# A change to a kernel

A Trainium2 kernel in Tile for eight cores. Each change is traced through the code before it is run; then its result is given, and at the end why.

## The inputs

From the reference program:

~~~python
kernel_name = 'mk_adaln_d1_jaxref_r8_6d157e'
~~~

The reference program's inputs, by name, type and shape, before any split over the cores:

~~~text
L0_attn_x: bfloat16 [2, 1024, 128]
L0_attn_Wk: bfloat16 [128, 128]
L0_attn_Wq: bfloat16 [128, 128]
L0_attn_Wv: bfloat16 [128, 128]
L0_attn_Wo: bfloat16 [128, 128]
L0_attn_bo: bfloat16 [128]
L0_attn_kln_w: bfloat16 [8]
L0_attn_kln_b: bfloat16 [8]
L0_attn_qln_w: bfloat16 [8]
L0_attn_qln_b: bfloat16 [8]
L0_ffn_router_w: bfloat16 [128, 8]
L0_ffn_w1: bfloat16 [8, 128, 512]
L0_ffn_b1: bfloat16 [8, 512]
L0_ffn_w2: bfloat16 [8, 512, 128]
L0_ffn_b2: bfloat16 [8, 128]
L0_c: bfloat16 [2, 128]
L0_wmod: bfloat16 [128, 768]
~~~

## The kernel

This version passes the check below.

~~~python
import numpy as np
import ml_dtypes
import concourse.bass as bass
import concourse.tile as tile
from concourse import mybir
from concourse.kernels.custom_comms.mesh import tile_mesh_allgather_device
F32 = mybir.dt.float32
BF = mybir.dt.bfloat16
U32 = mybir.dt.uint32
ACT = mybir.ActivationFunctionType
OP = mybir.AluOpType
AX = mybir.AxisListType
ENG = mybir.EngineType
GROUPS = [list(range(8))]
P = 128
EPS = 1e-5
ACT_EXPERTS = ((7,), (0, 2, 4))
def input_shard_spec():
    return {
        "L0_attn_x": ("core_a", None, None),
        "L0_c": ("core_a", None),
    }
def _const_table():
    p = np.arange(P)
    ident = np.eye(P)
    cen = ident - (p[:, None] // 8 == p[None, :] // 8) / 8.0
    blk8 = (p[:, None] // 8 == p[None, :] // 8) / 8.0
    strict = (p[:, None] < p[None, :]) * 1.0
    hm = (p[:, None] // 8 == np.arange(16)[None, :]) * 1.0
    io = np.broadcast_to(np.arange(8.0)[None, :], (P, 8))
    sel = np.array([[0.0 if q % 8 in s else 1.0 for s in ACT_EXPERTS] for q in p])
    return np.concatenate([ident, cen, blk8, strict, hm, io, sel], 1).astype(ml_dtypes.bfloat16)
def _core_table():
    out = np.zeros((8, P, 56))
    k = np.arange(P)
    m = np.arange(32)
    for pid in range(8):
        b, j = pid // 4, pid % 4
        out[pid, :, :32] = np.where(k[:, None] <= 4 * m[None, :] + j, 3.0e38, 0.0)
        for r in range(8):
            rb, rj = r // 4, r % 4
            out[pid, :, 32 + r] = rb == b
            out[pid, :, 40 + r] = rb == b and rj <= j
            out[pid, :, 48 + r] = rb < b
    return out.astype(ml_dtypes.bfloat16)
def kernel(tc: tile.TileContext, ins: dict, outs: list) -> None:
    nc = tc.nc
    x = ins["L0_attn_x"]
    out = outs[0]
    pid = nc.partition_id()
    j = pid % 4
    ctab = nc.inline_tensor(_const_table(), name="ctab")
    ptab = nc.inline_tensor(_core_table(), name="ptab")
    with (
        tc.tile_pool(name="cst", bufs=1) as cst,
        tc.tile_pool(name="wk", bufs=2) as wk,
        tc.tile_pool(name="pp", bufs=4) as pp,
        tc.tile_pool(name="sc", bufs=2, space=bass.MemoryType.PSUM) as scp,
        tc.tile_pool(name="nd", bufs=1, space=bass.MemoryType.PSUM) as ndp,
        tc.tile_pool(name="yp", bufs=1, space=bass.MemoryType.PSUM) as ypp,
        tc.tile_pool(name="mm", bufs=2, space=bass.MemoryType.PSUM) as mmp,
    ):
        xa = cst.tile([P, 8, P], BF, name="xa")
        x3 = x[0].rearrange("(k p) d -> p k d", p=P)
        cT = cst.tile([P, 1], BF, name="cT")
        ct = cst.tile([P, 4 * P + 26], BF, name="ct")
        wmod = cst.tile([P, 6 * P], BF, name="wmod")
        wkq = cst.tile([P, 2, P], BF, name="wkq")
        wv = cst.tile([P, P], BF, name="wv")
        nc.sync.dma_start(xa[:, 0:2, :], x3[:, 0:2, :])
        nc.scalar.dma_start(xa[:, 2:4, :], x3[:, 2:4, :])
        nc.scalar.dma_start(cT[:], ins["L0_c"][:, :].rearrange("a d -> d a"))
        nc.sync.dma_start(ct[:], ctab[:, :])
        nc.sync.dma_start(wmod[:, 0 : 2 * P], ins["L0_wmod"][:, 0 : 2 * P])
        nc.sync.dma_start(wkq[:, 0, :], ins["L0_attn_Wk"][:, :])
        nc.sync.dma_start(wkq[:, 1, :], ins["L0_attn_Wq"][:, :])
        nc.sync.dma_start(xa[:, 4:8, :], x3[:, 4:8, :])
        nc.sync.dma_start(wv[:], ins["L0_attn_Wv"][:, :])
        nc.sync.dma_start(wmod[:, 2 * P : 6 * P], ins["L0_wmod"][:, 2 * P : 6 * P])
        ident = ct[:, 0:P]
        cen = ct[:, P : 2 * P]
        blk8 = ct[:, 2 * P : 3 * P]
        strict = ct[:, 3 * P : 4 * P]
        hmask = ct[:, 4 * P : 4 * P + 16]
        eidx = ct[:, 4 * P + 16 : 4 * P + 24]
        esel = ct[0:8, 4 * P + 24 : 4 * P + 26]
        lnw = cst.tile([P, 4], BF, name="lnw")
        for i, n in enumerate(["L0_attn_kln_w", "L0_attn_qln_w", "L0_attn_qln_b"]):
            src = ins[n][:]
            nc.gpsimd.dma_start(
                lnw[:, i : i + 1],
                bass.AP(tensor=src.tensor, offset=src.offset, ap=[[0, 16], [1, 8], [1, 1]]),
            )
        pt = cst.tile([P, 56], BF, name="pt")
        nc.sync.dma_start(pt[:], ptab[bass.ds(pid, 1), :, :].rearrange("a p f -> (a p) f"))
        cmask = pt[:, 0:32]
        wo = cst.tile([P, P], BF, name="wo")
        nc.sync.dma_start(wo[:], ins["L0_attn_Wo"][:, :])
        bo = cst.tile([P, P], BF, name="bo")
        nc.sync.dma_start(bo[:], ins["L0_attn_bo"][:].partition_broadcast(P))
        xq = cst.tile([P, 2, P], BF, name="xq")
        nc.sync.dma_start(
            xq[:].unsqueeze(2),
            x[0].rearrange("(q p j) d -> p q j d", q=2, j=4)[:, :, bass.ds(j, 1), :],
        )
        rw = cst.tile([P, 8], BF, name="rw")
        nc.sync.dma_start(rw[:], ins["L0_ffn_router_w"][:, :])
        b1n = cst.tile([8, 512], BF, name="b1n")
        nc.sync.dma_start(b1n[:], ins["L0_ffn_b1"][:, :])
        b2t = cst.tile([8, P], BF, name="b2t")
        nc.sync.dma_start(b2t[:], ins["L0_ffn_b2"][:, :])
        w1 = cst.tile([P, 8, 512], BF, name="w1")
        w2 = cst.tile([P, 8, 4, P], BF, name="w2")
        for e in range(0, 8, 2):
            nc.sync.dma_start(w1[:, e : e + 2, :], ins["L0_ffn_w1"][e : e + 2].rearrange("e d f -> d e f"))
            nc.sync.dma_start(
                w2[:, e : e + 2], ins["L0_ffn_w2"][e : e + 2].rearrange("e (p t) d -> p e t d", t=4)
            )
        w1v = w1[:].rearrange("p e (f t) -> p e t f", t=4)
        order = tc.manual_schedule(engines={ENG.PE, ENG.Activation, ENG.DVE, ENG.Pool})
        order.__enter__()
        nc.scalar.preload_act_table_set("natural_log_exp_and_others")
        wz = cst.tile([P, 512], BF, name="wz")
        nc.vector.memset(wz[:], 0.0)
        def warm(k, n=512):
            wp = ypp.tile([P, 512], F32, tag="yp", name="wp")
            for _ in range(k):
                nc.tensor.matmul(wp[:, 0:n], wz[:, 0:P], wz[:, 0:n], start=True, stop=True)
        epsc = cst.tile([P, 1], F32, name="epsc")
        nc.vector.memset(epsc[:], EPS)
        c01 = cst.tile([P, 2, 2], F32, name="c01")
        nc.vector.memset(c01[:, :, 0:1], 0.0)
        nc.vector.memset(c01[:, :, 1:2], 1.0)
        vx = cst.tile([P, 8, 16, 9], BF, name="vx")
        nc.vector.memset(vx[:, :, :, 8:9], 1.0)
        pbd = cst.tile([P, 3, 2, 8, P], BF, name="pbd")
        for i in range(3):
            nc.vector.memset(pbd[:, i, :, :, 0 : 32 * (i + 1)], 0.0)
        ones = cst.tile([P, P], BF, name="ones")
        nc.gpsimd.memset(ones[:], 1.0)
        hmx = cst.tile([P, 16, P], BF, name="hmx")
        for hh in range(2):
            nc.gpsimd.tensor_copy(
                hmx[:, 8 * hh : 8 * hh + 8], hmask[:, 8 * hh : 8 * hh + 8].unsqueeze(2).to_broadcast([P, 8, P])
            )
        qsc = cst.tile([P, 2], F32, name="qsc")
        kws = wk.tile([P, 1], F32, name="kws")
        nc.gpsimd.tensor_scalar(kws[:], lnw[:, 0:1], 8.0 ** -0.5, None, OP.mult)
        nc.gpsimd.tensor_tensor(qsc[:], lnw[:, 1:3], kws[:].to_broadcast([P, 2]), OP.mult)
        es = cst.tile([8, 2], F32, name="es")
        idf = cst.tile([P, P], F32, name="idf")
        nc.gpsimd.tensor_copy(es[:], esel)
        nc.gpsimd.tensor_copy(idf[:], ident)
        st = wk.tile([P, 8, 6], F32, name="st")
        mv = wk.tile([P, 8, 2], F32, name="mv")
        rs = wk.tile([P, 8], F32, name="rs")
        xn = cst.tile([P, 8, P], BF, name="xn")
        hT = cst.tile([P, 8, P], BF, name="hT")
        def ln_stats(hf):
            for kt in range(4 * hf, 4 * hf + 4):
                nc.vector.bn_stats(st[:, kt, :], xa[:, kt, :])
            for kt in range(4 * hf, 4 * hf + 4):
                nc.vector.bn_aggr(mv[:, kt, :], st[:, kt, :])
        def ln_rs(hf):
            ks = slice(4 * hf, 4 * hf + 4)
            nc.scalar.activation(rs[:, ks], mv[:, ks, 1], ACT.Ln, bias=epsc[:])
            nc.scalar.activation(rs[:, ks], rs[:, ks], ACT.Exp, scale=-0.5)
        def ln_xn(eng, kt):
            eng.tensor_scalar(
                xn[:, kt, :], xa[:, kt, :], mv[:, kt, 0:1], rs[:, kt : kt + 1], OP.subtract, OP.mult
            )
        def ln_tp(kt, tp):
            nc.tensor.transpose(tp[:, kt % 4, :], xn[:, kt, :], ident)
        def ln_h(k0, k1, tp):
            nc.vector.tensor_scalar(
                hT[:, k0:k1, :], tp[:, k0 % 4 : k0 % 4 + k1 - k0, :], mc[:, 1:2], mc[:, 0:1], OP.mult, OP.add
            )
        se = wk.tile([P, 1], F32, name="se")
        sil = cst.tile([P, 1], BF, name="sil")
        mc = cst.tile([P, 4], F32, name="mc")
        def modulation(g):
            modc = mmp.tile([P, 2], F32, tag="mm", name="modc")
            for n in range(2):
                i = 3 * g + n
                nc.tensor.matmul(modc[:, n : n + 1], wmod[:, i * P : (i + 1) * P], sil[:], start=True, stop=True)
            nc.vector.tensor_tensor(mc[:, 2 * g : 2 * g + 2], modc[:], c01[:, 0, :], OP.add)
        gg = cst.tile([P, 2, P], F32, name="gg")
        wog = cst.tile([P, P], BF, name="wog")
        xqg = cst.tile([P, 2, P], F32, name="xqg")
        silb = cst.tile([P, P], BF, name="silb")
        grow = {}
        def gates_mm(g):
            grow[g] = mmp.tile([P, P], F32, tag="mm", name="modr")
            nc.tensor.matmul(grow[g][:], silb[:], wmod[:, (2 + 3 * g) * P : (3 + 3 * g) * P], start=True, stop=True)
        def gates(g):
            mr = wk.tile([P, P], F32, name="mr")
            nc.vector.tensor_copy(mr[:], grow[g][:])
            sg = wk.tile([P, P], F32, name="sg")
            ab = wk.tile([P, P], F32, name="ab")
            nc.gpsimd.tensor_scalar(sg[:], mr[:], 0.0, 2.0, OP.is_ge, OP.mult)
            nc.gpsimd.tensor_scalar(sg[:], sg[:], -1.0, None, OP.add)
            nc.gpsimd.tensor_tensor(ab[:], sg[:], mr[:], OP.mult)
            nc.gpsimd.tensor_scalar(ab[:], ab[:], 0.25, None, OP.max)
            nc.gpsimd.tensor_tensor(gg[:, g, :], sg[:], ab[:], OP.mult)
            if g == 0:
                nc.gpsimd.tensor_tensor(wog[:], wo[:], gg[:, 0, :], OP.mult)
                bog = wk.tile([P, P], F32, name="bog")
                nc.gpsimd.tensor_tensor(bog[:], bo[:], gg[:, 0, :], OP.mult)
                for qt in range(2):
                    nc.gpsimd.tensor_tensor(xqg[:, qt, :], xq[:, qt, :], bog[:], OP.add)
        wT = cst.tile([P, 2, P], BF, name="wT")
        wc = cst.tile([P, 2, P], BF, name="wc")
        kT = cst.tile([P, 8, P], BF, name="kT")
        qp = cst.tile([P, 2, P], BF, name="qp")
        qm = cst.tile([P, 2, 16, P], BF, name="qm")
        hTj = hT[:].rearrange("p k (m j) -> p k m j", j=4)
        class KProj:
            def __init__(self, k0, k1, pool, tag):
                self.k0, self.k1, self.n = k0, k1, (k1 - k0) * P
                self.pool, self.tag = pool, tag
            def mm(self):
                self.ps = self.pool.tile([P, 2, self.n], F32, tag=self.tag, name="kps")
                nc.tensor.matmul(
                    self.ps[:, 0, :],
                    wc[:, 0, :],
                    hT[:, self.k0 : self.k1, :].rearrange("p a b -> p (a b)"),
                    start=True,
                    stop=True,
                )
            def sq(self):
                self.sqt = wk.tile([P, self.n], BF, tag="sq", name="sq")
                nc.scalar.activation(self.sqt[:], self.ps[:, 0, :], ACT.Square)
            def var(self):
                nc.tensor.matmul(self.ps[:, 1, :], blk8, self.sqt[:], start=True, stop=True)
            def ln(self):
                self.rk = wk.tile([P, self.n], F32, tag="rk", name="rk")
                nc.scalar.activation(self.rk[:], self.ps[:, 1, :], ACT.Ln, bias=epsc[:])
            def exp(self):
                nc.scalar.activation(self.rk[:], self.rk[:], ACT.Exp, scale=-0.5)
            def mul(self):
                nc.vector.tensor_tensor(
                    kT[:, self.k0 : self.k1, :].rearrange("p a b -> p (a b)"), self.ps[:, 0, :], self.rk[:], OP.mult
                )
        class QProj(KProj):
            def __init__(self, qt):
                KProj.__init__(self, 0, 1, mmp, "mm")
                self.qt = qt
            def mm(self):
                self.ps = mmp.tile([P, 2, P], F32, tag="mm", name="qps")
                nc.tensor.matmul(
                    self.ps[:, 0, :].rearrange("p (a b c) -> p a b c", b=32, c=1),
                    wc[:, 1, :],
                    hTj[:, 4 * self.qt : 4 * self.qt + 4, :, bass.ds(j, 1)],
                    start=True,
                    stop=True,
                )
            def mul(self):
                self.qh = wk.tile([P, P], F32, name="qh")
                nc.vector.tensor_tensor(self.qh[:], self.ps[:, 0, :], self.rk[:], OP.mult)
            def aff(self):
                nc.vector.tensor_scalar(qp[:, self.qt, :], self.qh[:], qsc[:, 0:1], qsc[:, 1:2], OP.mult, OP.add)
        def mask_q(qt, h0, h1, eng=nc.vector):
            eng.tensor_tensor(
                qm[:, qt, h0:h1, :],
                qp[:, qt, :].unsqueeze(1).to_broadcast([P, h1 - h0, P]),
                hmx[:, h0:h1, :],
                OP.mult,
            )
        class VProj:
            def __init__(self, hf):
                self.hf = hf
            def mm(self):
                pool, tag = (scp, "sc") if self.hf == 0 else (ypp, "yp")
                self.ps = pool.tile([P, 4, P], F32, tag=tag, name="vps")
                for kt in range(4):
                    nc.tensor.matmul(self.ps[:, kt, :], hT[:, 4 * self.hf + kt, :], wv[:], start=True, stop=True)
            def ev(self, act):
                k = 4 * self.hf
                o = vx[:, k : k + 4, :, 0:8].rearrange("p k h i -> p (k h) i")
                i = self.ps[:].rearrange("p k (h i) -> p (k h) i", i=8)
                if act:
                    nc.scalar.activation(o, i, ACT.Copy)
                else:
                    nc.vector.tensor_copy(o, i)
        nd = ndp.tile([P, 2, 16, 9], F32, name="nd")
        units = [(qt, hh, kt) for qt in range(2) for hh in range(2) for kt in range(4 * qt + 4)]
        spt = {}
        ppt = {}
        def scores(u, c):
            qt, hh, kt = units[u]
            m0 = max(0, 32 * (kt - 4 * qt))
            if u == 0:
                spt[u, c] = (
                    mmp.tile([P, 4, P], F32, tag="mm", name="s0")
                    if c == 0
                    else ypp.tile([P, 4, P], F32, tag="yp", name="s0")
                )[:]
            elif c == 0:
                s = scp.tile([P, 8, P], F32, tag="sc", name="s")
                spt[u, 0], spt[u, 1] = s[:, 0:4], s[:, 4:8]
                spt[u] = s
            nc.tensor.matmul(
                spt[u, c][:, :, m0:P],
                kT[:, kt, :],
                qm[:, qt, 8 * hh + 4 * c : 8 * hh + 4 * c + 4, m0:P],
                start=True,
                stop=True,
            )
        def expo(u):
            qt, hh, kt = units[u]
            i = kt - 4 * qt
            m0 = max(0, 32 * i)
            if i <= 0:
                pb = pp.tile([P, 8, P], BF, tag="pb", name="pb")[:]
            else:
                pb = pbd[:, i - 1, hh]
            if u == 0:
                for c in range(2):
                    nc.scalar.activation(pb[:, 4 * c : 4 * c + 4, :], spt[u, c], ACT.Exp)
            else:
                nc.scalar.activation(pb[:, :, m0:P], spt.pop(u)[:, :, m0:P], ACT.Exp)
            ppt[u] = pb
        def causal(u):
            qt, hh, kt = units[u]
            i = kt - 4 * qt
            if i >= 0:
                pb = ppt[u]
                eng = nc.vector
                eng.tensor_tensor(
                    pb[:, :, 32 * i : 32 * i + 32],
                    pb[:, :, 32 * i : 32 * i + 32],
                    cmask.unsqueeze(1).to_broadcast([P, 8, 32]),
                    OP.min,
                )
        def av(u):
            qt, hh, kt = units[u]
            pb = ppt.pop(u)
            for h in range(8):
                nc.tensor.matmul(
                    nd[:, qt, 8 * hh + h, :],
                    pb[:, h, :],
                    vx[:, kt, 8 * hh + h, :],
                    start=(hh, kt, h) == (0, 0, 0),
                    stop=(hh, kt, h) == (1, 4 * qt + 3, 7),
                    skip_group_check=True,
                )
        x1 = cst.tile([P, 2, P], F32, name="x1")
        h2T = cst.tile([P, 2, P], BF, name="h2T")
        em = cst.tile([P, 2, 8], BF, name="em")
        em32 = cst.tile([P, 2, 8], F32, name="em32")
        gk = cst.tile([P, 2], F32, name="gk")
        acc = cst.tile([P, 2, P], F32, name="acc")
        class Post:
            def __init__(self, qt):
                self.qt = qt
            def norm(self):
                rd = wk.tile([P, 16], F32, name="rd")
                nc.vector.reciprocal(rd[:], nd[:, self.qt, :, 8])
                self.o = wk.tile([P, 16, 8], BF, name="o")
                nc.vector.tensor_tensor(
                    self.o[:], nd[:, self.qt, :, 0:8], rd[:].unsqueeze(2).to_broadcast([P, 16, 8]), OP.mult
                )
            def tr(self):
                otp = mmp.tile([P, P], BF, tag="mm", name="otp")
                nc.tensor.transpose(otp[:], self.o[:].rearrange("p h i -> p (h i)"), ident)
                self.oT = wk.tile([P, P], BF, name="oT")
                nc.vector.tensor_copy(self.oT[:], otp[:])
            def wo(self):
                op = mmp.tile([P, P], F32, tag="mm", name="op")
                nc.tensor.matmul(op[:], self.oT[:], wog[:], start=True, stop=True)
                xr = x1[:, self.qt, :]
                nc.vector.tensor_tensor(xr, op[:], xqg[:, self.qt, :], OP.add)
                s2 = wk.tile([P, 6], F32, name="s2")
                self.m2 = wk.tile([P, 2], F32, name="m2")
                nc.vector.bn_stats(s2[:], xr)
                nc.vector.bn_aggr(self.m2[:], s2[:])
            def ln(self):
                self.r2 = wk.tile([P, 1], F32, name="r2")
                nc.scalar.activation(self.r2[:], self.m2[:, 1:2], ACT.Ln, bias=epsc[:])
                nc.scalar.activation(self.r2[:], self.r2[:], ACT.Exp, scale=-0.5)
            def hn(self):
                self.h = wk.tile([P, P], BF, name="hn")
                nc.vector.tensor_scalar(
                    self.h[:], x1[:, self.qt, :], self.m2[:, 0:1], self.r2[:], OP.subtract, OP.mult
                )
            def tr2(self):
                tp = mmp.tile([P, P], BF, tag="mm", name="tp2")
                nc.tensor.transpose(tp[:], self.h[:], ident)
                nc.vector.tensor_scalar(h2T[:, self.qt, :], tp[:], mc[:, 3:4], mc[:, 2:3], OP.mult, OP.add)
        class Route:
            def __init__(self, qt):
                self.qt = qt
            def mm(self):
                self.lg = mmp.tile([P, 8], F32, tag="mm", name="lg")
                nc.tensor.matmul(self.lg[:], h2T[:, self.qt, :], rw[:], start=True, stop=True)
            def pick(self):
                qt = self.qt
                self.ls = wk.tile([P, 8], F32, name="ls")
                nc.vector.tensor_copy(self.ls[:], self.lg[:])
                mx = wk.tile([P, 8], F32, name="mx")
                nc.vector.max(mx[:], self.ls[:])
                ix = wk.tile([P, 8], U32, name="ix")
                nc.vector.max_index(ix[:], mx[:], self.ls[:])
                self.nmx = wk.tile([P, 1], F32, name="nmx")
                nc.vector.tensor_scalar(self.nmx[:], mx[:, 0:1], -1.0, None, OP.mult)
                ixf = wk.tile([P, 1], F32, name="ixf")
                nc.vector.tensor_copy(ixf[:], ix[:, 0:1])
                nc.vector.tensor_scalar(em[:, qt, :], eidx, ixf[:], None, OP.is_equal)
                nc.gpsimd.tensor_copy(em32[:, qt, :], em[:, qt, :])
            def gate(self):
                ex = wk.tile([P, 8], F32, name="ex")
                sm = wk.tile([P, 1], F32, name="sm")
                nc.scalar.activation(ex[:], self.ls[:], ACT.Exp, bias=self.nmx[:], accum_out=sm[:])
                nc.vector.reciprocal(gk[:, self.qt : self.qt + 1], sm[:])
            def bias(self):
                etp = mmp.tile([8, P], BF, tag="mm", name="etp")
                nc.tensor.transpose(etp[:], em[:, self.qt, :], ident)
                self.eT = wk.tile([8, P], BF, name="eT")
                nc.vector.tensor_copy(self.eT[:], etp[:])
            def bias2(self):
                yb = mmp.tile([P, P], F32, tag="mm", name="yb")
                nc.tensor.matmul(yb[:], self.eT[:], cb[:, self.qt, :], start=True, stop=True)
                nc.scalar.activation(acc[:, self.qt, :], yb[:], ACT.Copy)
        rk_in = cst.tile([P, 8, P], BF, name="rk_in")
        rk_row = cst.tile([P, 8, P], BF, name="rk_row")
        rk_all = cst.tile([P, 8, P], BF, name="rk_all")
        def rank_weights():
            def bc(k):
                return pt[:, 32 + 8 * k : 40 + 8 * k].unsqueeze(2).to_broadcast([P, 8, P])
            on, ii = (t.unsqueeze(1).to_broadcast([P, 8, P]) for t in (strict, ident))
            nc.gpsimd.tensor_tensor(rk_in[:], on, bc(0), OP.mult)
            nc.gpsimd.tensor_tensor(rk_all[:], ii, bc(1), OP.mult)
            nc.gpsimd.tensor_tensor(rk_in[:], rk_in[:], rk_all[:], OP.add)
            nc.gpsimd.tensor_copy(rk_row[:], bc(0))
            nc.gpsimd.tensor_copy(rk_all[:], bc(2))
        b1t = cst.tile([P, 8, 4], BF, name="b1t")
        b1f = cst.tile([P, 8, 4], F32, name="b1f")
        nb1 = cst.tile([P, 8, 4], F32, name="nb1")
        cb = cst.tile([8, 2, P], BF, name="cb")
        bsb = cst.tile([P, 8], F32, name="bsb")
        def bias_in():
            btp0 = mmp.tile([P, 4, 8], BF, tag="mm", name="btp0")
            for t in range(4):
                nc.tensor.transpose(btp0[:, t, :], b1n[:].rearrange("e (f t) -> e t f", t=4)[:, t, :], ident[0:8, 0:8])
            nc.vector.tensor_copy(b1t[:].rearrange("p e t -> p t e"), btp0[:])
            nc.gpsimd.tensor_scalar(nb1[:], b1t[:], -1.0, None, OP.mult)
            nc.gpsimd.tensor_copy(b1f[:], b1t[:])
        def bias_mid():
            bps = mmp.tile([P, 8], F32, tag="mm", name="bps")
            for e in range(8):
                for f in range(4):
                    nc.tensor.matmul(bps[:, e : e + 1], w2[:, e, f, :], b1t[:, e, f : f + 1], start=f == 0, stop=f == 3)
            nc.vector.tensor_copy(bsb[:], bps[:])
        def bias_out():
            btp = mmp.tile([8, P], F32, tag="mm", name="btp")
            nc.tensor.transpose(btp[:], bsb[:], idf[:])
            for qt in range(2):
                nc.vector.scalar_tensor_tensor(cb[:, qt, :], btp[:], es[:, qt : qt + 1], b2t[:], OP.mult, OP.add)
        hps = {}
        def moe_up(qt, e):
            act = e in ACT_EXPERTS[qt]
            pool, tag = (mmp, "mm") if qt == 0 else (scp, "sc")
            hp = pool.tile([P, 4, P], F32, tag=tag, name="hp")
            h1 = wk.tile([P, 4, P], BF, name="h1", bufs=4)
            for f in range(4):
                nc.tensor.matmul(hp[:, f, :], w1v[:, e, f, :], h2T[:, qt, :], start=True, stop=True)
            if act:
                for f in range(4):
                    nc.scalar.activation(h1[:, f, :], hp[:, f, :], ACT.Relu, bias=b1f[:, e, f : f + 1])
            else:
                nc.vector.tensor_tensor(
                    h1[:], hp[:], nb1[:, e, :].unsqueeze(2).to_broadcast([P, 4, P]), OP.max
                )
            hps[qt, e] = h1
        def moe_down(qt, e):
            h1 = hps.pop((qt, e))
            pool, tag = (mmp, "mm") if qt == 1 and e % 2 else (ypp, "yp")
            yp = pool.tile([P, P], F32, tag=tag, name="yp")
            for f in range(4):
                nc.tensor.matmul(yp[:], h1[:, f, :], w2[:, e, f, :], start=f == 0, stop=f == 3)
            nc.vector.scalar_tensor_tensor(
                acc[:, qt, :], yp[:], em32[:, qt, e : e + 1], acc[:, qt, :], OP.mult, OP.add
            )
        q0, q1 = QProj(0), QProj(1)
        ka, kb = KProj(0, 2, mmp, "mm"), KProj(2, 4, scp, "sc")
        kc, kd = KProj(4, 6, mmp, "mm"), KProj(6, 8, mmp, "mm")
        v0, v1 = VProj(0), VProj(1)
        warm(8)
        nc.scalar.activation(se[:], cT[:], ACT.Exp, scale=-1.0)
        ln_stats(0)
        ln_rs(0)
        nc.vector.tensor_scalar(se[:], se[:], 1.0, None, OP.add)
        nc.vector.reciprocal(se[:], se[:])
        nc.vector.tensor_tensor(sil[:], se[:], cT[:], OP.mult)
        ln_xn(nc.vector, 0)
        modulation(0)
        wtp = scp.tile([P, 2, P], BF, tag="sc", name="wtp")
        for a in range(2):
            nc.tensor.transpose(wtp[:, a, :], wkq[:, a, :], ident)
        nc.scalar.activation(wT[:], wtp[:], ACT.Copy)
        tpa = mmp.tile([P, 4, P], BF, tag="mm", name="tpa")
        tpb = mmp.tile([P, 4, P], BF, tag="mm", name="tpb")
        warm(1)
        ln_tp(0, tpa)
        ln_xn(nc.vector, 1)
        ln_tp(1, tpa)
        ln_xn(nc.vector, 2)
        wcp = scp.tile([P, 2, P], F32, tag="sc", name="wcp")
        for a in range(2):
            nc.tensor.matmul(wcp[:, a, :], wT[:, a, :], cen, start=True, stop=True)
        nc.scalar.activation(wc[:], wcp[:], ACT.Copy)
        ln_tp(2, tpb)
        ln_h(0, 2, tpa)
        ln_xn(nc.vector, 3)
        warm(1)
        ln_tp(3, tpb)
        ln_h(2, 4, tpb)
        nc.vector.tensor_copy(silb[:], sil[:].to_broadcast([P, P]))
        warm(1)
        ka.mm()
        q0.mm()
        kb.mm()
        v0.mm()
        ka.sq()
        q0.sq()
        ka.var()
        q0.var()
        warm(5)
        ln_stats(1)
        v0.ev(False)
        ka.ln()
        q0.ln()
        ka.exp()
        q0.exp()
        nc.scalar.activation(rs[:, 4:8], mv[:, 4:8, 1], ACT.Ln, bias=epsc[:])
        kb.sq()
        nc.scalar.activation(rs[:, 4:8], rs[:, 4:8], ACT.Exp, scale=-0.5)
        kb.var()
        warm(2)
        ka.mul()
        q0.mul()
        ln_xn(nc.vector, 4)
        q0.aff()
        ln_xn(nc.vector, 5)
        mask_q(0, 0, 4)
        mask_q(0, 4, 8)
        mask_q(0, 8, 16, nc.gpsimd)
        kb.ln()
        kb.exp()
        scores(0, 0)
        scores(0, 1)
        kb.mul()
        ln_xn(nc.vector, 6)
        ln_xn(nc.vector, 7)
        scores(1, 0)
        scores(1, 1)
        tp1 = mmp.tile([P, 4, P], BF, tag="mm", name="tp1")
        for kt in range(4, 8):
            ln_tp(kt, tp1)
        ln_h(4, 8, tp1)
        p0, p1, r0, r1 = Post(0), Post(1), Route(0), Route(1)
        todo = {
            0: [],
            1: [q1.mm],
            2: [q1.sq, q1.var],
            3: [q1.ln, q1.exp, q1.mul, q1.aff, lambda: gates_mm(0)],
            4: [lambda: mask_q(1, 0, 8), lambda: gates(0), v1.mm],
            5: [lambda: v1.ev(False)],
            6: [kc.mm, lambda: mask_q(1, 8, 16, nc.gpsimd)],
            7: [kc.sq, kc.var, lambda: modulation(1)],
            8: [kc.ln, kd.mm, p0.norm],
            9: [kc.exp, kc.mul, kd.sq, kd.var, p0.tr],
            10: [kd.ln, kd.exp, p0.wo, bias_in],
            11: [kd.mul, p0.ln, p0.hn],
            12: [p0.tr2, bias_mid],
            13: [r0.mm, r0.pick, bias_out],
            14: [r0.gate, r0.bias, lambda: gates_mm(1)],
            15: [r0.bias2, lambda: gates(1), rank_weights],
        }
        up_at = {15: 0, 16: 1, 17: 2, 18: 3, 19: 4, 20: 5, 22: 6}
        dn_at = {16: [0], 17: [1], 18: [2], 19: [3], 21: [4], 22: [5]}
        n = len(units)
        for u in range(n):
            if u >= 1 and u + 1 < n:
                scores(u + 1, 0)
                scores(u + 1, 1)
            expo(u)
            causal(u)
            if u >= 1:
                av(u - 1)
            for f in todo.get(u, []):
                f()
            for e in dn_at.get(u, []):
                moe_down(0, e)
            if u in up_at:
                moe_up(0, up_at[u])
        av(n - 1)
        p1.norm()
        moe_up(0, 7)
        p1.tr()
        moe_down(0, 6)
        warm(1)
        p1.wo()
        moe_down(0, 7)
        p1.ln()
        p1.hn()
        warm(5)
        p1.tr2()
        warm(2)
        r1.mm()
        moe_up(1, 0)
        r1.pick()
        eall = cst.tile([P, 8, 16], BF, name="eall")
        tile_mesh_allgather_device(
            tc, eall[:], em[:].rearrange("p q e -> p (q e)"), "R p f -> S p R f", replica_groups=GROUPS
        )
        moe_up(1, 1)
        r1.gate()
        r1.bias()
        r1.bias2()
        yq = cst.tile([P, 2, P], BF, name="yq")
        yall = cst.tile([P, 2, 8, P], BF, name="yall")
        ov = out.rearrange("b (q p j) d -> q p b (j d)", q=2, j=4)
        pps = {}
        g2 = wk.tile([P, 2], F32, name="g2")
        def rank_mm(q):
            pps[q] = mmp.tile([P, 8], F32, tag="mm", name="pps")
            todo = [(rk_in[:, r, :], eall[:, r, 8 * q : 8 * q + 8]) for r in range(8)]
            todo += [(rk_all[:, r, :], eall[:, r, 8 * i : 8 * i + 8]) for r in range(8) for i in range(2)]
            if q:
                todo += [(rk_row[:, r, :], eall[:, r, 0:8]) for r in range(8)]
            for i, (w, v) in enumerate(todo):
                nc.tensor.matmul(pps[q][:], w, v, start=i == 0, stop=i == len(todo) - 1)
        def keep(q):
            pj = wk.tile([P, 8], F32, name="pj")
            pos = wk.tile([P, 1], F32, name="pos")
            nc.vector.scalar_tensor_tensor(
                pj[:], pps[q][:], 1.0, em32[:, q, :], OP.mult, OP.mult, accum_out=pos[:]
            )
            nc.vector.tensor_scalar(
                g2[:, q : q + 1], pos[:], 256.5, gk[:, q : q + 1], OP.is_le, OP.mult
            )
        def finish(q):
            yt = wk.tile([P, P], F32, name="yt")
            nc.vector.scalar_tensor_tensor(yt[:], acc[:, q, :], g2[:, q : q + 1], gg[:, 1, :], OP.mult, OP.mult)
            nc.vector.tensor_tensor(yq[:, q, :], yt[:], x1[:, q, :], OP.add)
            tile_mesh_allgather_device(tc, yall[:, q], yq[:, q, :], "R p f -> S p R f", replica_groups=GROUPS)
            nc.sync.dma_start(ov[q], yall[:, q].rearrange("p (b j) d -> p b (j d)", b=2))
        for e in range(2, 10):
            if e < 8:
                moe_up(1, e)
            moe_down(1, e - 2)
            if e == 5:
                rank_mm(0)
                rank_mm(1)
                keep(0)
            if e == 6:
                finish(0)
                keep(1)
        finish(1)
        order.__exit__(None, None, None)
~~~

## The check

Each version is built for the chip and then run in the instruction-level simulator with its race detector on. The run must end, and the outputs must be finite and agree with the reference within bounds. A version can fail by a data race, a semaphore race, a deadlock, NaN or inf, wrong values, a read of memory that it has not written, or a refusal by the build. The simulator fills memory that was never written with NaN and refuses most reads of bytes that still belong to an earlier tile. Tile gives a tile its slot at its first write; tiles of one tag take their slots in the order in which the code first writes them, while other ready work may be reordered; a deadlock over slots is found when the kernel is built. The race detector takes semaphore waits and drains, with what follows from them, as order. Queue order serves between TensorE's matmuls and transposes, except in the row-tile case below; on another engine it does not order a compute instruction's write after an earlier compute instruction's read, whatever the distance. It also counts as data races, when nothing orders them, two engines on one PSUM bank and 32-partition quadrant, reads included; two matmuls from different row tiles of one tiling mode into one bank and quadrant; and two Pool instructions in which different Q7 cores both read or both write the same 16 partitions, the cores being counted from each operand's start partition. A wait on an engine's compute instruction covers its earlier compute instructions. Most reads of SBUF or PSUM bytes last written under another tensor's name are refused, padding included.

## Change 1, to the kernel above

~~~diff
--- before.py
+++ after.py
@@ -445,12 +445,14 @@
             nc.vector.tensor_copy(b1t[:].rearrange("p e t -> p t e"), btp0[:])
             nc.gpsimd.tensor_scalar(nb1[:], b1t[:], -1.0, None, OP.mult)
             nc.gpsimd.tensor_copy(b1f[:], b1t[:])
-        def bias_mid():
-            bps = mmp.tile([P, 8], F32, tag="mm", name="bps")
-            for e in range(8):
+        def bias_mid(k):
+            bps = mmp.tile([P, 2], F32, tag="mm", name="bps")
+            for e in (2 * k, 2 * k + 1):
                 for f in range(4):
-                    nc.tensor.matmul(bps[:, e : e + 1], w2[:, e, f, :], b1t[:, e, f : f + 1], start=f == 0, stop=f == 3)
-            nc.vector.tensor_copy(bsb[:], bps[:])
+                    nc.tensor.matmul(
+                        bps[:, e % 2 : e % 2 + 1], w2[:, e, f, :], b1t[:, e, f : f + 1], start=f == 0, stop=f == 3
+                    )
+            nc.vector.tensor_copy(bsb[:, 2 * k : 2 * k + 2], bps[:])
         def bias_out():
             btp = mmp.tile([8, P], F32, tag="mm", name="btp")
             nc.tensor.transpose(btp[:], bsb[:], idf[:])
@@ -560,20 +562,20 @@
         ln_h(4, 8, tp1)
         p0, p1, r0, r1 = Post(0), Post(1), Route(0), Route(1)
         todo = {
-            0: [],
-            1: [q1.mm],
+            0: [lambda: warm(1)],
+            1: [q1.mm, lambda: warm(1)],
             2: [q1.sq, q1.var],
-            3: [q1.ln, q1.exp, q1.mul, q1.aff, lambda: gates_mm(0)],
+            3: [q1.ln, q1.exp, q1.mul, q1.aff, lambda: gates_mm(0), lambda: warm(1)],
             4: [lambda: mask_q(1, 0, 8), lambda: gates(0), v1.mm],
-            5: [lambda: v1.ev(False)],
-            6: [kc.mm, lambda: mask_q(1, 8, 16, nc.gpsimd)],
-            7: [kc.sq, kc.var, lambda: modulation(1)],
-            8: [kc.ln, kd.mm, p0.norm],
-            9: [kc.exp, kc.mul, kd.sq, kd.var, p0.tr],
-            10: [kd.ln, kd.exp, p0.wo, bias_in],
-            11: [kd.mul, p0.ln, p0.hn],
-            12: [p0.tr2, bias_mid],
-            13: [r0.mm, r0.pick, bias_out],
+            5: [lambda: v1.ev(False), kc.mm],
+            6: [kc.sq, lambda: mask_q(1, 8, 16, nc.gpsimd), kd.mm],
+            7: [kc.var, lambda: modulation(1), lambda: warm(1)],
+            8: [kc.ln, kc.exp, kc.mul, kd.sq, p0.norm, bias_in, lambda: warm(1)],
+            9: [kd.var, p0.tr, lambda: bias_mid(0)],
+            10: [kd.ln, kd.exp, kd.mul, p0.wo, lambda: bias_mid(1)],
+            11: [p0.ln, p0.hn, lambda: bias_mid(2)],
+            12: [p0.tr2, lambda: bias_mid(3)],
+            13: [r0.mm, r0.pick, bias_out, lambda: warm(1)],
             14: [r0.gate, r0.bias, lambda: gates_mm(1)],
             15: [r0.bias2, lambda: gates(1), rank_weights],
         }
~~~

### Trace

1. Hunks in order.
- Hunk 1: `bias_mid` gains an argument `k`. Its PSUM tile `bps` (pool `mmp`, tag "mm") goes from `[P, 8]` to `[P, 2]` and is taken four times. Columns `2*k` and `2*k+1` of `bsb` are filled per call.
- Hunk 2: the `todo` table. `warm(1)` is added at units 0, 1, 3, 7, 8 and 13 (pool `ypp`, tag "yp", one slot). `kc.mm` moves from unit 6 to 5, `kc.sq` from 7 to 6, `kd.mm` from 8 to 6. `kc.var` and `modulation(1)` stay at 7. `kc.exp` and `kc.mul` move from 9 to 8, `kd.sq` to 8, `kd.mul` from 11 to 10, `bias_in` from 10 to 8. The four `bias_mid` parts sit at 9 to 12.

2. `bias_mid(k)` indices. For k=0, e is 0 and 1, `e % 2` gives columns 0 and 1, and `bsb[:, 0:2]` is written. For k=1, e is 2 and 3, into `bsb[:, 2:4]`. For k=3, e is 6 and 7, into `bsb[:, 6:8]`. All eight columns are written before `bias_out` at unit 13 transposes `bsb`.
Does the `start` flag of column 1 spoil column 0? The PSUM page of the Trainium skill says `first_mm` clears the bank's bits and not its data. Column 0's group of four has ended by then, so the sums are right. `b1t` is written by `bias_in` at unit 8, ahead of unit 9. This hunk closes as correct.

3. `warm(1)` and the single "yp" slot. Holders of "yp" are the warm tiles, `s0` for unit 0's c=1 half, the `v1` tile `vps`, and later `yp`. `s0` is written before the loop and last read by `expo(0)` on ScalarE. `todo[0]` runs after `expo(0)`, so warm's first matmul waits on an ACT read that stands earlier and depends only on earlier scores.
At unit 4 `v1.mm` takes the slot after the warm of unit 3. `v1.ev` reads it at unit 5, and the next warm is at unit 7, later than that. At 13, the first `moe_down` is still at unit 16. No cycle arises here.

4. The "mm" tag has `bufs=2`. Could it have more room? PSUM use in banks: `sc` holds tiles of 8×128×4 = 4096 bytes, two banks each, two slots, so 4; `nd` is 1152 bytes, 1; `yp` 1; `mm` at 2 KiB, two slots, 2. That totals 8 banks, and "mm" has exactly two slots.
First trips: unit 1 `q1.mm` takes one slot, which is last read by `q1.mul` at unit 3. Unit 3 `gates_mm(0)` takes the other, which is read by `tensor_copy(mr[:], grow[g][:])` in `gates(0)` at unit 4. Both are released by instructions that stand before unit 5's list. So both slots can be free when `kc.mm` comes.

5. Middle trip, units 5 to 8, with slots named A and B.
- Unit 5: `kc.mm` writes its `ps` of `[P, 2, 256]` F32, 2048 bytes. It takes A.
- Unit 6: `kc.sq` reads A. `kd.mm` takes B.
- Unit 7: `kc.var` writes A. Then `modulation(1)` makes `modc = mmp.tile([P, 2], F32, tag="mm", name="modc")` and its first matmul needs a slot.

Is either slot released by then? A is last read by `kc.mul`, which reads `self.ps[:, 0, :]` and stands in unit 8's list. B is last read by `kd.mul` in unit 10's list. Neither precedes unit 7's matmul in the code.

6. A slot wait on a later instruction is harmful only if that instruction is stuck behind the waiter. The release of A needs `kc.ln` and `kc.exp` on ScalarE, then `kc.mul` on VectorE.
ScalarE at unit 8: `expo(8)` needs `scores(8, ...)`, which is issued at the start of unit 7, before `modulation(1)` on TensorE. `kc.ln` needs `kc.var`, also ahead of it. So ScalarE can reach `kc.exp`.
VectorE: `modulation(1)` ends with `nc.vector.tensor_tensor(mc[:, 2 * g : 2 * g + 2], modc[:], c01[:, 0, :], OP.add)`. That add stands in unit 7, and `kc.mul` stands in unit 8 behind it, with `causal(8)` between when the unit has a mask. The add reads `modc`, so it waits for the matmuls. The matmuls wait for A, A waits for `kc.mul`, and `kc.mul` is behind the add on VectorE.

7. Can the scheduler lift `kc.mul` over the add? The engine order is fixed by `order = tc.manual_schedule(engines={ENG.PE, ENG.Activation, ENG.DVE, ENG.Pool})`, entered before all of this and left only at the end. VectorE (DVE) and TensorE (PE) are both in the set, so their written order is taken as the issue order. How `manual_schedule` is built is not printed, but its name and the hand-interleaved lists leave that reading. Tile's rule that tiles of one tag are first written in code order also keeps `modc` ahead of every later "mm" tile, so no other tile can help.

8. Contrast with the unchanged order, as a test of the reasoning. There, `kc.mm` is at 6, `modc` at 7 takes the other slot, its add frees it in unit 7, and `kd.mm` at 8 reuses it. `kc.mul` at 9 frees A before `p0.tr` asks. At no point are there three live tiles whose release lies behind the waiter. The new order puts `kd.mm` ahead of `modulation(1)` and creates exactly that third claim.

9. Remaining places, briefly. Unit 8's `bias_in` takes "mm" after `kc.mul` in its list, and unit 9's `otp` and `bps` alternate with `kd` still live; each of those tiles is drained by its own copy before the next is written. The tag "sq" has two slots, for `kc` at 6 and `kd` at 8, and `kc.var` at 7 has read the first. "rk" is likewise fine. `vx` and `kT` for units 8 onward: kT[4:6] is first read by `scores(12, ...)`, issued in unit 11, after `kc.mul` at 8; kT[6:8] is written at unit 10, before unit 14's scores. No fault there.

10. Weighing. One fault was found: a cycle through slot A of "mm", from the `modc` matmul to `kc.mul` on VectorE to the `mc` add and back to the matmul. It holds on every schedule that keeps VectorE's written order. It would be met when the kernel is built, before any value is computed. The only doubt is whether the manual schedule lets VectorE reorder. The forecast is a deadlock over slots.

Verdict before the run: it deadlocks (chance of passing: 4 in 100).

### Result

The version deadlocked.

~~~text
concourse.bass_interp.DeadlockException: Deadlock detected!
Tile modc_499 (needed by I-500, InstMatmult from kernel.py::185) is waiting for a slot of tag 'mm' of pool 'mm' (bufs=2); all of that tag's slots are held by kps_465, kps_483.
If the tiles on a line above must be live at the same time, raise bufs= for their tag or give some of them another tag.
Core 0, ins I-501, InstMatmult from kernel.py::185 deadlocked waiting for instruction I-500, InstMatmult from kernel.py::185 to start in instruction I-501
Core 0, ins I-502, InstTensorTensor from kernel.py::186 deadlocked waiting for instruction I-501, InstMatmult from kernel.py::185 to complete in instruction I-502
Core 0, ins I-502, InstTensorTensor from kernel.py::186 deadlocked waiting for instruction I-500, InstMatmult from kernel.py::185 to complete in instruction I-502
Core 0, ins I-504, InstMatmult from kernel.py::128 deadlocked waiting for instruction I-501, InstMatmult from kernel.py::185 to start in instruction I-504
Core 0, ins I-506, InstMatmult from kernel.py::302 deadlocked waiting for instruction I-504, InstMatmult from kernel.py::128 to start in instruction I-506
Core 0, ins I-507, InstMatmult from kernel.py::302 deadlocked waiting for instruction I-506, InstMatmult from kernel.py::302 to start in instruction I-507
Core 0, ins I-510, InstMatmult from kernel.py::339 deadlocked waiting for instruction I-507, InstMatmult from kernel.py::302 to start in instruction I-510
Core 0, ins I-511, InstMatmult from kernel.py::339 deadlocked waiting for instruction I-510, InstMatmult from kernel.py::339 to start in instruction I-511
Core 0, ins I-512, InstMatmult from kernel.py::339 deadlocked waiting for instruction I-510, InstMatmult from kernel.py::339 to start in instruction I-512
Core 0, ins I-512, InstMatmult from kernel.py::339 deadlocked waiting for instruction I-511, InstMatmult from concourse/ke
~~~

## Trying a fix

Steps 5 and 6 found this cycle: `modc_499` is the tile of `modulation(1)`, its holders `kps_465` and `kps_483` are those of `kc.mm` and `kd.mm`, and I-502 is the `mc` add ahead of `kc.mul`. `modc` must get its slot before `kd.mm` claims one.

~~~diff
--- before.py
+++ after.py
@@ -569,6 +569,6 @@
             4: [lambda: mask_q(1, 0, 8), lambda: gates(0), v1.mm],
             5: [lambda: v1.ev(False), kc.mm],
-            6: [kc.sq, lambda: mask_q(1, 8, 16, nc.gpsimd), kd.mm],
-            7: [kc.var, lambda: modulation(1), lambda: warm(1)],
+            6: [kc.sq, lambda: mask_q(1, 8, 16, nc.gpsimd)],
+            7: [kc.var, lambda: modulation(1), kd.mm, lambda: warm(1)],
             8: [kc.ln, kc.exp, kc.mul, kd.sq, p0.norm, bias_in, lambda: warm(1)],
             9: [kd.var, p0.tr, lambda: bias_mid(0)],
~~~

At unit 7 `modc` takes the slot beside `kc`, its add frees that slot, and `kd.mm` takes it. `kc.mul` frees the other before `bias_in`; `btp0`, `otp` and `bps` then pass through it in turn, each drained by a copy written before the next tile. `kd.sq` still follows `kd.mm`, and no tile or PSUM bank is added. The remaining risk is a fault in the later units that the deadlock hid; the recount of their slots shows none. Chance of passing: 93 in 100.

The patched version passed the check.

The pass confirms that the slot cycle is gone and that it hid no second fault from the check; the patched version was not run on a chip. The patch cures the fault. It gives up `kd.mm` in unit 6, though unit 7 is still ahead of the first kernel's unit 8. By the code, `modulation(1)` could instead stand before `kc.mm`. No hunk was tested alone.

## Why change 1 failed

The deciding rule is two slots for tag 'mm' with a fixed engine order. The slot count is in the code and the message; the order comes from the `manual_schedule` line, and the deadlock fits it.

In the first kernel the same call in unit 7, `modulation(1)`, was safe because `kd.mm` stood in unit 8, after the add had released `modc`.

On a chip. The build stops while the instructions are being ordered, so no program exists and nothing reaches a chip.

The trace in hindsight. No fault was found in the steps that decided the verdict, 5 and 6. Step 4's total recounts to 4 + 1 + 1 + 2 = 8 banks, and step 8's comparison with the first kernel holds.

Step 7 rested on how `manual_schedule` works, which is not printed; it said so, and the deadlock fits its reading. Step 9 named no second fault. The `bias_mid` parts and the `warm(1)` calls that steps 2 and 3 passed keep their units in the patched version, and its run raised nothing against them or against what step 9 passed.

To carry over. When a hand-ordered schedule moves a tile's first write or its last use, list for each later tile of that tag which instructions release the slots. If every release must wait, through its data or through the order of an engine, for the waiting tile's first write, the order cannot be built.
